# A change to a kernel

A Trainium2 kernel in raw Bass. Each change is traced through the code before it is run; then its result is given, and at the end why.

## The inputs

The reference program's inputs, by name, type and shape:

~~~text
L0_attn_x: float32 [16, 256, 128]
L0_attn_Wq: float32 [128, 128]
L0_attn_bq: float32 [128]
L0_attn_Wk: float32 [128, 128]
L0_attn_bk: float32 [128]
L0_attn_Wv: float32 [128, 128]
L0_attn_bv: float32 [128]
L0_attn_Wo: float32 [128, 128]
L0_attn_bo: float32 [128]
L0_ffn_norm1_w: float32 [128]
L0_ffn_norm2_w: float32 [128]
L0_ffn_wq: float32 [128, 128]
L0_ffn_wk: float32 [128, 128]
L0_ffn_wv: float32 [128, 128]
L0_ffn_wo: float32 [128, 128]
L0_ffn_router_w: float32 [128, 8]
L0_ffn_sh_gate: float32 [128, 256]
L0_ffn_sh_up: float32 [128, 256]
L0_ffn_sh_down: float32 [256, 128]
L0_ffn_e_gate: float32 [8, 128, 256]
L0_ffn_e_up: float32 [8, 128, 256]
L0_ffn_e_down: float32 [8, 256, 128]
L1_attn_W: float32 [400, 128]
L1_ffn_router_w: float32 [8, 128]
L1_ffn_router_b: float32 [8]
L1_ffn_experts_inter: float32 [7, 128, 512]
L1_ffn_experts_out: float32 [7, 512, 128]
~~~

## The kernel

This version passes the check below. Parts that the changes do not touch are left out, as marked.

~~~python
from contextlib import ExitStack
import concourse.bass as bass
from concourse import mybir
import numpy as np
F32 = mybir.dt.float32
F16 = mybir.dt.float16
BF16 = mybir.dt.bfloat16
I32 = mybir.dt.int32
U32 = mybir.dt.uint32
ALU = mybir.AluOpType
ACT = mybir.ActivationFunctionType
AX = mybir.AxisListType
ds = bass.ds
P = 128
NB, S, D = 16, 256, 128
NT = NB * S
NTILE = NT // P
TC = S // P
H, DH = 16, 8
NG, NJ = 4, 4
NE = 8
# ... lines 22 to 26 left out
SCALE = float(DH) ** -0.5
MASKED = -1e30
LIFT = 64
C_IDENT = 0
C_TRI = 128
C_LATE = 384
C_AFTER = 512
C_COL = C_AFTER + P
K_QUERY, K_KEY = 0, 1
C_PRI = C_COL + 2
# ... lines 37 to 43 stand in the diff
    c[:, C_IDENT:C_IDENT + P] = np.eye(P)
    c[:, C_TRI:C_TRI + P] = p[:, None] <= p[None, :]
    c[:, C_TRI + P:C_TRI + 2 * P] = 1.0
    c[:, C_LATE:C_LATE + P] = np.where(p[:, None] > p[None, :], MASKED, 0.0)
    c[:, C_AFTER:C_AFTER + P] = p[:, None] > p[None, :]
    r = p % 32
# ... lines 50 to 58 stand in the diff
        return
    eng.wait_ge(sem, b * per + k)
class Link:
    def __init__(self, eng, sem, per, b):
        self.eng, self.sem, self.per, self.b, self.k = eng, sem, per, b, 0
# ... lines 64 to 67 left out
        self.eng.wait_ge(self.sem, self.b * self.per + self.k)
    def also(self, ins):
        self.k += 1
        ins.then_inc(self.sem, 1)
    def skip_to(self, k):
# ... lines 73 to 83 stand in the diff
        self.mask = sb("mask", c8, BF16)
# ... lines 85 to 96 stand in the diff
        pri = cst[:, C_PRI:C_PRI + NE].unsqueeze(1).to_broadcast([P, n, NE])
        if k == 0:
            lk(dve.tensor_reduce(one, logits, AX.X, ALU.max))
# ... lines 100 to 127 stand in the diff
    taken = list(held)
    def clear():
        nc.clear_and_free_semaphores(taken)
        nc.all_engine_barrier()
    def take(name):
# ... lines 133 to 136 left out
SOFT_STEPS = 2 * NB
SHIFT_LAST = 31
# ... lines 139 to 141 left out
SOFT_AT = {"T": -43, "QK": -37, "V": -31, "PR": 46, "MXb": 2, "OTb": 29, "MXa": -8, "YT": 43, "OTa": 22}
def soft_layers(nc, X, XB, cst, QK, Vx, weights, experts, split, arriving, w, cstb, dram):
    NU, NS, NPT = H // 2, H, 8
    NPART, LIFT_FROM = 3 * (NE + 1), 4
    STEPS = range(-3, SOFT_STEPS + 2)
    with ExitStack() as ctx:
        take = semaphores(nc, ctx, arriving.semaphores)
        def sb(name, shape, dt):
            return ctx.enter_context(nc.sbuf_tensor(f"{name}S", shape, dt))
        def pb(name, shape, dt):
            return ctx.enter_context(nc.psum_tensor(f"{name}S", shape, dt))
        def sem(name):
            return take(f"{name}S")
# ... lines 155 to 210 left out
        def held_before(name, t):
            ring = BANK_B if name in BANK_B else BANK_A
            place = 24 * t + SOFT_AT[name]
# ... lines 214 to 218 left out
        def reach(eng, sem, count):
            if count > 0:
                eng.wait_ge(sem, count)
# ... lines 222 to 265 left out
        def _(pool):
# ... lines 267 to 283 left out
            def split_low(t):
                whole, halves = part_of(t)
                pool.wait_ge(s_high, t - LIFT_FROM + 1)
                pool.tensor_tensor(halves[1], whole, halves[0], ALU.subtract).then_inc(s_split, 1)
# ... lines 288 to 298 left out
            def late_weights(k):
                flat, norm, route0 = arriving.flat, arriving.norm, arriving.route0
# ... lines 301 to 305 left out
                elif k == 3:
                    pool.tensor_scalar(route0[:], route0[:], float(LIFT), None, ALU.mult).then_inc(s_late, 1)
# ... lines 308 to 314 left out
                elif k == 6:
                    pool.tensor_copy(cstb[:, 0:P], cst[:, C_IDENT:C_IDENT + P]).then_inc(s_late, 1)
# ... lines 317 to 330 left out
        def _(act):
# ... lines 332 to 344 left out
            def high(t):
                reach(act, full["QK"], t + 1)
                ps = bank("QK").rearrange("p (a s) -> p a s", a=2)
# ... lines 348 to 360 left out
            def lift(t):
                whole, halves = part_of(t)
# ... lines 363 to 365 left out
            def split_high(t):
                whole, halves = part_of(t)
# ... lines 368 to 404 left out
        def _(dve):
# ... lines 406 to 423 left out
            def low(t):
                dve.wait_ge(s_hi, t + 1)
                ps = bank("QK").rearrange("p (a s) -> p a s", a=2)
# ... lines 427 to 446 left out
            def take_out(t):
                kind, b = t // NB, t % NB
                dve.wait_ge(full["PR"], t + 1)
                ps = bank("PR")[:, 0:TC * D].rearrange("p (c d) -> p c d", c=TC)
# ... lines 451 to 467 left out
            def largest(t, n):
# ... lines 469 to 472 left out
                at = 2 * (2 * (u % 2) + n % 2) + u // 2 % 2
# ... lines 474 to 494 left out
        def _(pe):
            ident = cst[:, C_IDENT:C_IDENT + P]
            def bank_free(name, t):
                at = held_before(name, t)
# ... lines 499 to 550 left out
            def both_scores(t, u):
# ... lines 552 to 557 left out
                for k in range(2):
# ... lines 559 to 565 left out
                    for c in range(TC):
                        rows = slice(c * P, (c + 1) * P)
                        cols = slice(c * S, (c + 1) * S)
                        if has(t + 1):
                            part = slice(band, band + SHIFT_LAST)
                            scored = pe.matmul(score_ps[:, k, cols], QK[part, new, g, 0, rows], QK[part, new, g, 1, :],
                                               start=True, stop=True)
                        if has(t):
                            part = slice(other, other + 32)
# ... lines 575 to 624 left out
POWER_AT = {"T": -14, "CS": -7, "QK": -13, "V": -10, "OT0": 14, "OT2": 13, "OT1": 15, "RT": 32, "RL": 33}
MULT_BY_DVE = ()
def power_layer(nc, X, cst, cstb, QK, Vx, w, Y, chosen, router, bias, yd, wi, wo, dram):
    NU, NE, NA, NW, WD, WU = H // 2, 4, 4, 12, 4 * P, 6 * P
    EXPERTS, EARLY = 8, (NB - 2) * TC
    STEPS = range(-3, NB + 5)
    AWAKE, AGAIN = {("T", 0): 24, ("QK", 0): 3, ("V", 0): 5, ("CS", 0): 4, ("QK", 1): 3, ("V", 1): 5, "scores": 6}, 2
    with ExitStack() as ctx:
        take = semaphores(nc, ctx)
        def sb(name, shape, dt):
            return ctx.enter_context(nc.sbuf_tensor(f"{name}P", shape, dt))
        def pb(name, banks):
            return ctx.enter_context(nc.psum_tensor(f"{name}P", [P, banks, 512], F32))
        def sem(name):
            return take(f"{name}P")
# ... lines 640 to 677 left out
        s_zero = sem("s_zero")
# ... lines 679 to 711 left out
        s_choose = sem("s_choose")
        s_odds = sem("s_odds")
# ... lines 714 to 717 left out
        def held_before(name, t):
            order = list(POWER_AT)
            ring = POWER_B if name in POWER_B else POWER_A
            at = (NU * t + POWER_AT[name], order.index(name))
# ... lines 722 to 724 left out
        def reach(eng, sem, count):
            if count > 0:
                eng.wait_ge(sem, count)
# ... lines 728 to 749 left out
        def _(sp):
# ... lines 751 to 758 left out
            def spread_decays(t):
                reach(sp, s_decay, NU * (t - 1))
                reach(sp, s_m, 96 * t)
                for k, (done, count) in enumerate(((s_part, t + 1), (s_rest, 2 * t + 1), (s_rest, 2 * t + 2))):
                    sp.wait_ge(done, count)
                    for role in range(2):
                        sp.dma_start(M[3 * role + k:P:32, t % 2, :, role, :], parts[:, k, :]).then_inc(s_m, 16)
            rows = yd.rearrange("(t p) d -> p t d", p=P)
            def store(t):
                sp.wait_ge(s_Y, t + 1)
                part = slice(t * TC, t * TC + TC)
                sp.dma_start(rows[:, part, 0:D], Y[:, part, :]).then_inc(s_stored, 16)
            sp.wait_ge(s_zero, 5)
# ... lines 772 to 783 left out
            sp.wait_ge(s_stored, 16 * NB)
            sp.wait_ge(s_w, 16 * EXPERTS)
        @block.gpsimd
        def _(pool):
            pool.memset(eps[:, 0:1], EPS_POW).then_inc(s_zero, 1)
            pool.memset(eps[:, 1:2], EPS_LN).then_inc(s_zero, 1)
            def fixed_rows():
                for role, at in enumerate((K_QUERY, K_KEY)):
                    pool.tensor_copy(M[:, :, :, role, :].rearrange("p a g s -> p (a g) s"),
                                     cst[:, C_COL + at:C_COL + at + 1].unsqueeze(2).to_broadcast([P, 2 * NG, S]))\
                        .then_inc(s_zero, 1)
                pool.memset(Vk[:], 0.0).then_inc(s_zero, 1)
            def normalized(t, c):
# ... lines 797 to 799 left out
                pool.tensor_scalar(y[:, c, :], batch_rows(t)[c], mv[:, c, 0:1], rs[:, c:c + 1],
                                   ALU.subtract, ALU.mult).then_inc(s_y, 1)
            def normalized_out(t, c):
# ... lines 803 to 805 left out
                pool.tensor_scalar(tmp[:, c, :], yn[:, c, :], pmv[:, c, 0:1], prs[:, c:c + 1],
                                   ALU.subtract, ALU.mult).then_inc(s_tmp, 1)
# ... lines 808 to 811 left out
            for t in STEPS:
                for u in range(NU):
                    n = NU * t + u - 2
                    if 0 <= n < NU * NB and n % NU not in MULT_BY_DVE:
# ... lines 816 to 829 left out
        def _(act):
# ... lines 831 to 838 left out
            def values(t):
                reach(act, full["V"], t + 1)
                reach(act, free["V"], t)
                wide = bank("V").rearrange("p (c s) -> p c s", c=TC)
                act.activation(ge[:], wide[:, :, D:D + H], ACT.Abs).then_inc(s_ge, 1)
                reach(act, s_pv, NG * (t - 2))
                act.activation(Vx[:, t % 3, :, :, 0:DH], wide[:, :, 0:D].rearrange("p c (h d) -> p c h d", d=DH),
                               ACT.Copy).then_inc(s_ge, 1)
            def softplus(t):
                act.wait_ge(s_ge, 4 * t + 2)
                act.activation(ge[:], ge[:], ACT.Exp, scale=-1.0).then_inc(s_ge, 1)
# ... lines 850 to 854 left out
            def in_root(t):
# ... lines 856 to 859 left out
                act.activation(rs[:], lv[:, 0, :], ACT.Exp, scale=-0.5).then_inc(s_rs, 1)
            def out_root(t):
# ... lines 862 to 865 left out
                act.activation(prs[:], lv[:, 1, :], ACT.Exp, scale=-0.5).then_inc(s_prs, 1)
            def factors(t):
                reach(act, full["CS"], t + 1)
                reach(act, s_yn, t - 2)
                act.activation(fac[:, t % 3, :, :], bank("CS")[:, S:S + 2 * H].rearrange("p (a h) -> p a h", a=2),
                               ACT.Exp).then_inc(s_fac, 1)
            def route_root(t):
# ... lines 873 to 876 left out
                act.activation(rrs[:], rlv[:], ACT.Exp, scale=-0.5).then_inc(s_rrs, 1)
# ... lines 878 to 880 left out
                    last = act.activation(Y[:, t * TC + c, :], batch_rows(t)[c], ACT.Identity, bias=rnm[:, c:c + 1],
                                          scale=rrs[:, c:c + 1])
                last.then_inc(s_Y, 1)
            def route_turned(t):
                act.wait_ge(full["RT"], t + 1)
# ... lines 886 to 894 stand in the diff
                act.activation(PT[:, n % NW, :], A[:, n % NA, :], ACT.Square, bias=eps[:, 0:1]).then_inc(s_sq, 1)
            act.preload_act_table_set("natural_log_exp_and_others")
            act.wait_ge(s_zero, 2)
            for t in STEPS:
                for u in range(NU):
                    n = NU * t + u
                    if has(t):
                        act.wait_ge(s_decay, n + 1)
                        weighted(act, n - NE)
                        act.activation(E[:, n % NE, :], decay_ps[:, n % 2, :], ACT.Exp).then_inc(s_taken, 1)
                    if 0 <= n - 1 < NU * NB:
# ... lines 906 to 923 left out
                        route_root(t - 3)
                    if u == 7 and has(t - 3):
                        route_norm(t - 3)
                    if u == 1 and has(t - 4):
# ... lines 928 to 933 stand in the diff
                reach(dve, s_y, 2 * t)
                for c in range(TC):
                    dve.bn_stats(stats[:, c, :], batch_rows(t)[c]).then_inc(s_ln, 1)
                for c in range(TC):
                    dve.wait_ge(s_ln, 4 * t + c + 1)
                    dve.bn_aggr(mv[:, c, :], stats[:, c, :]).then_inc(s_ln, 1)
            def low(t):
                dve.wait_ge(s_hi, t + 1)
                dve.tensor_tensor(HL[:, t % 3, 1:4:2, :], bank("QK").rearrange("p (a s) -> p a s", a=2),
                                  HL[:, t % 3, 0:3:2, :], ALU.subtract).then_inc(free["QK"], 1)
            def log_gates(t):
# ... lines 945 to 947 left out
                dve.scalar_tensor_tensor(lg[:], x, 0.0, ge[:], ALU.min, ALU.subtract).then_inc(free["V"], 1)
            def decay_rows(t):
                dve.wait_ge(s_part, t + 1)
                reach(dve, s_m, 96 * t)
                dve.tensor_tensor(rest[:], bank("CS")[0:H, 0:S], parts[:, 0, :], ALU.subtract).then_inc(free["CS"], 1)
# ... lines 953 to 955 left out
                dve.tensor_tensor(parts[:, 2, :], rest[:], parts[:, 1, :], ALU.subtract).then_inc(s_rest, 1)
# ... lines 957 to 960 left out
            def far_keys(t):
                dve.wait_ge(s_fac, t + 1)
                dve.wait_ge(s_ge, 4 * t + 2)
                if t == 0:
                    dve.wait_ge(s_zero, 5)
                reach(dve, s_pv, NG * (t - 2))
                dve.tensor_tensor(Vk[:, t % 3, :, 0:DH + 1], Vx[:, t % 3, 0, :, 0:DH + 1],
                                  fac[:, t % 3, 0, :].unsqueeze(2).to_broadcast([P, H, DH + 1]), ALU.mult)\
# ... lines 969 to 971 left out
            def far_sums(t):
                dve.wait_ge(full["OT2"], t + 1)
                reach(dve, s_yn, t)
                dve.tensor_tensor(far[:], turned("OT2")[:, :, 0:DH + 1],
                                  fac[:, t % 3, 1, :].unsqueeze(2).to_broadcast([P, H, DH + 1]), ALU.mult)\
                   .then_inc(free["OT2"], 1)
            def divide(t, c, v, done):
                dve.reciprocal(rc[:, c, :], v[:, :, DH]).then_inc(s_rc, 1)
                dve.wait_ge(s_rc, 2 * t + c + 1)
                dve.tensor_tensor(yn[:, c, :].rearrange("p (h d) -> p h d", d=DH), v[:, :, 0:DH],
                                  rc[:, c, :].unsqueeze(2).to_broadcast([P, H, DH]), ALU.mult).then_inc(done, 1)
# ... lines 983 to 1008 left out
            def route_shift(t):
                dve.wait_ge(s_rrs, 2 * t + 2)
                dve.scalar_tensor_tensor(rnm[:], rmv[:, :, 0], -1.0, rrs[:], ALU.mult, ALU.mult).then_inc(s_rnm, 1)
            choosing = Link(dve, s_choose, 0, 0)
# ... lines 1013 to 1018 stand in the diff
            def take_logits(t):
                dve.wait_ge(full["RL"], t + 1)
                dve.tensor_tensor(chosen.logits[:, t * TC:t * TC + TC, :],
                                  bank("RL")[:, S:S + TC * 8].rearrange("p (c e) -> p c e", c=TC),
                                  bias[:].unsqueeze(1).to_broadcast([P, TC, 8]), ALU.add).then_inc(free["RL"], 1)
            for t in STEPS:
                for u in range(NU):
# ... lines 1026 to 1039 left out
                    if 0 <= n - 2 < NU * NB and (n - 2) % NU in MULT_BY_DVE:
# ... lines 1041 to 1065 left out
                    if 0 <= NU * (t - NB - 1) + u - 2 < chosen.COUNT:
                        choose(NU * (t - NB - 1) + u - 2)
            dve.wait_ge(free["RL"], NB)
        @block.tensor
        def _(pe):
            ident = cst[:, C_IDENT:C_IDENT + P]
# ... lines 1072 to 1076 left out
            def project(t):
                pe.wait_ge(free["T"], t + 1)
                for k, name in enumerate(("wq", "wk")):
# ... lines 1080 to 1086 left out
            def cumulate(t):
                pe.wait_ge(free["V"], t + 1)
                pe.matmul(bank("CS")[0:H, 0:S], lg[:, 0, :], cst[:, C_TRI:C_TRI + S], start=True, stop=False)
                pe.matmul(bank("CS")[0:H, P:S], lg[:, 1, :], cst[:, C_TRI:C_TRI + P], start=False, stop=True)
# ... lines 1091 to 1125 left out
            def near_blocks(n):
# ... lines 1127 to 1131 left out
                for k in range(2):
                    g = 2 * (u // NJ) + k
                    for c in range(TC):
                        rows = slice(c * P, (c + 1) * P)
# ... lines 1136 to 1171 left out
            for t in STEPS:
                for u in range(NU):
# ... lines 1174 to 1179 left out
                    for name, place in POWER_AT.items():
# ... lines 1181 to 1183 left out
                        at = held_before(name, b)
                        if t < 0:
                            keep_awake(AWAKE.get((name, b), 0))
                        if at is not None:
                            pe.wait_ge(free[at[0]], at[1] + 1)
# ... lines 1189 to 1213 left out
        self.flat = sb("flat", [P, 3, D], F32)
# ... lines 1215 to 1222 left out
def load_weights(nc, cst, arriving, X, QK, Vx, w, weights, dram):
    with ExitStack() as ctx:
        take = semaphores(nc, ctx)
        def sem(name):
            return take(name)
        names = ["wq0", "wk0", "wv0", "wo0", "wq2", "wk2", "wv2"]
        rows = ctx.enter_context(nc.sbuf_tensor("rows", [P, len(names), D], F32))
# ... lines 1230 to 1234 left out
        ones = ctx.enter_context(nc.sbuf_tensor("ones", [NJ, NG, S], F16))
# ... lines 1236 to 1238 left out
        s_zero = sem("s_zero")
# ... lines 1240 to 1243 left out
        block = ctx.enter_context(nc.Block())
        @block.sync
        def _(sp):
            for k, src in enumerate([dram["L0_attn_Wq"], dram["L0_attn_Wk"], dram["L0_attn_Wv"], dram["L0_attn_Wo"]]):
                sp.dma_start(rows[:, k, :], src).then_inc(s_rows, 16)
            xt = dram["L0_attn_x"].rearrange("b (c p) d -> p (b c) d", p=P)
            for k, (at, to) in enumerate(zip(arriving.CHUNKS, arriving.CHUNKS[1:])):
                sp.dma_start(X[:, at:to, :], xt[:, at:to, :]).then_inc(arriving.s_x[k], 16)
                if k == 0:
                    sp.dma_start(rows[:, 4:7, :], dram["L1_attn_W"][0:3 * D, :].rearrange("(a p) d -> p a d", a=3))\
                        .then_inc(s_rows, 16)
            for k, name in enumerate(["L0_ffn_wq", "L0_ffn_wk", "L0_ffn_wv"]):
                sp.dma_start(arriving.flat[:, k, :], dram[name]).then_inc(arriving.s_flat, 16)
# ... lines 1257 to 1262 left out
        def _(act):
# ... lines 1264 to 1270 left out
            act.wait_ge(s_zero, 2)
            for k in range(3):
                act.dma_start(QK[SHIFT_LAST:P:32, k, :, 1, :], ones[:]).then_inc(s_one, 16)
            act.wait_ge(s_one, 48)
        @block.gpsimd
        def _(pool):
            pool.memset(QK[:].rearrange("p a g k s -> p (a g k s)").bitcast(F32), 0.0).then_inc(s_zero, 1)
            pool.memset(ones[:], 1.0).then_inc(s_zero, 1)
            pool.memset(Vx[:], 0.0).then_inc(s_zero, 1)
            pool.wait_ge(s_zero, 3)
            pool.memset(Vx[:, :, :, :, DH:DH + 1], 1.0).then_inc(s_zero, 1)
        @block.tensor
        def _(pe):
            pe.wait_ge(s_rows, 128)
            for k in range(len(names)):
                pe.transpose(turned[:, k, 0:P], rows[:, k, :], cst[:, 0:P]).then_inc(s_turned, 1)
# ... lines 1287 to 1289 left out
            pe.matmul(turned[:, 0, 0:D], cst[0:1, C_TRI + P:C_TRI + 2 * P], bias_o[:], start=False, stop=True)\
              .then_inc(s_out, 1)
            pe.matmul(turned[:, 1, 0:NE], cst[0:1, C_TRI + P:C_TRI + 2 * P], bias_r[:], start=True, stop=True)\
              .then_inc(s_out, 1)
        @block.vector
        def _(dve):
            for k, name in enumerate(("wq", "wk", "wv", "wo")):
# ... lines 1297 to 1299 left out
            dve.tensor_scalar(spread_v[:], cst[:, C_TRI + P:C_TRI + 2 * P], bias_v[:, 0:1], None, ALU.mult)\
# ... lines 1301 to 1310 left out
            dve.tensor_copy(weights[2]["wv"][:, D:D + H].rearrange("p (j a k) -> p a j k", j=NJ, a=2),
                            turned[:, 7, 0:H].rearrange("p (a j k) -> p a j k", j=NJ, a=2))
            dve.tensor_copy(w["router1"][:], turned[:, 7, H:H + NE])
            dve.wait_ge(s_out, 1)
            dve.tensor_copy(weights[0]["bo"][:], turned[:, 0, 0:D])
# ... lines 1316 to 1348 stand in the diff
        in_row = sb("in_row", [P, 2 * T, P], BF16)
        in_tile = sb("in_tile", [P, 2 * T, NSLOT], BF16)
        found = sb("found", [P, 2 * T, 2, NSLOT], BF16)
        who = sb("who", [P, 2, NSLOT])
        empty = sb("empty", [P, NSLOT])
# ... lines 1354 to 1418 stand in the diff
               dve.tensor_scalar(pick[:, :, 1], who[:, 0, :], T + 0.5, None, ALU.is_gt),
               dve.scalar_tensor_tensor(number[:], who[:, 0, :], float(P), who[:, 1, :], ALU.mult, ALU.add))
            lk(dve.scalar_tensor_tensor(to[:, 0, :], number[:], -float(P), empty[:], ALU.add, ALU.add))
            lk(dve.tensor_tensor(to[:, 1, :], to[:, 0, :], late[:], ALU.add))
# ... lines 1423 to 1438 stand in the diff
                    act.wait_ge(s_row, t - 1)
                act.activation(off[:, t % 2, :], cst[:, C_Q:C_Q + P], ACT.Abs, bias=away[:, t:t + 1]).then_inc(s_off, 1)
                act.wait_ge(s_off, t + 1)
                act.activation(in_row[:, t, :], off[:, t % 2, :], ACT.Relu, scale=-1.0, bias=1.0).then_inc(s_row, 1)
        @block.sync
        def _(sp):
            sp.wait_ge(s_zero, 1)
# ... lines 1446 to 1470 stand in the diff
BEYOND = 1 << 20
def gated_layer(nc, X, XB, cst, cstb, split, norm, router):
    NBLK, TB, EX, FC = 8, 4, NE + 1, F0 // P
    NQ = EX * FC
# ... lines 1475 to 1477 left out
    with ExitStack() as ctx:
        take = semaphores(nc, ctx)
        def sb(name, shape, dt=F32):
            return ctx.enter_context(nc.sbuf_tensor(f"g{name}", shape, dt))
        def sem(name):
            return take(f"g{name}")
# ... lines 1484 to 1492 left out
        c8 = [P, TB, NE]
        lg = sb("lg", c8)
        pr = sb("pr", c8)
        p2 = sb("p2", c8)
        sc = sb("sc", c8)
        th = sb("th", c8)
        odds = sb("odds", c8)
        sel = sb("sel", [P, 2, TB, NE])
        m = sb("m", [P, 2, TB])
        one = sb("one", [P, TB])
        two = sb("two", [P, TB])
# ... lines 1504 to 1515 left out
        gate_ps = ctx.enter_context(nc.psum_tensor("gate_ps", [P, 2, 512], F32))
        up_ps = ctx.enter_context(nc.psum_tensor("up_ps", [P, 3, 512], F32))
        down_ps = ctx.enter_context(nc.psum_tensor("down_ps", [P, 2, 512], F32))
        turn_ps = ctx.enter_context(nc.psum_tensor("gturn_ps", [P, 512], F32))
# ... lines 1520 to 1542 left out
        block = ctx.enter_context(nc.Block())
        ROUTE, SHIFTED, SPREAD_OF = 27, 3, 22
        def has(t):
            return 0 <= t < NBLK
        def reach(eng, sem, count):
            if count > 0:
                eng.wait_ge(sem, count)
# ... lines 1550 to 1552 left out
        def _(pool):
# ... lines 1554 to 1563 left out
            def low(n):
                e, c = unit(n)
                pool.wait_ge(s_high, n + 1)
                pool.tensor_tensor(hid[:, n // FC % NHID, 1, c, :], prod[:, n % NPROD, :], hid[:, n // FC % NHID, 0, c, :],
                                   ALU.subtract).then_inc(s_hid, 1)
# ... lines 1569 to 1638 left out
        def _(act):
# ... lines 1640 to 1649 left out
            def tanh_of_logits(t):
                act.wait_ge(s_route, ROUTE * t + SHIFTED)
                act.activation(th[:], pr[:], ACT.Tanh, scale=0.5).then_inc(s_tanh, 1)
            def tanh_of_spread(t):
                act.wait_ge(s_route, ROUTE * t + SPREAD_OF)
                act.activation(two[:], one[:], ACT.Tanh, scale=0.5).then_inc(s_tanh, 1)
# ... lines 1656 to 1684 left out
        def _(dve):
            def wide(ap):
                return ap.unsqueeze(2).to_broadcast(c8)
# ... lines 1688 to 1694 left out
            def in_low(t):
                dve.wait_ge(s_hi, t + 1)
                dve.scalar_tensor_tensor(hT[:, t % 2, 1, :], turn_ps[:], norm[:, 0:1], hT[:, t % 2, 0, :],
                                         ALU.mult, ALU.subtract).then_inc(s_lo, 1)
            def route(t, part):
                pri = cst[:, C_PRI:C_PRI + NE].unsqueeze(1).to_broadcast(c8)
# ... lines 1701 to 1805 left out
def capped_mixture(nc, idx_in, idx_out, pick, noop, xe, Y, X, cst, cstb, wi, wo, out, yd, od):
    NX, TB, FC = NE - 1, CAP // P, F1 // P
    NBLK = NTILE // TB
    with ExitStack() as ctx:
        take = semaphores(nc, ctx)
        def sb(name, shape, dt=F32):
            return ctx.enter_context(nc.sbuf_tensor(f"c{name}", shape, dt))
        def sem(name):
            return take(f"c{name}")
# ... lines 1815 to 1822 left out
        two = sb("two", [P, TB, 2])
# ... lines 1824 to 1826 left out
        ps = ctx.enter_context(nc.psum_tensor("cps", [P, 8, 512], F32))
# ... lines 1828 to 1849 left out
        def _(sp):
            sp.wait_ge(s_sent[0], 16 * TB * 4)
            sp.wait_ge(s_sent[1], 16 * TB * 3)
            rows = od.rearrange("(c t p) d -> c p t d", c=2, p=P)
# ... lines 1854 to 1863 left out
        def _(pool):
# ... lines 1865 to 1881 left out
            def residual(n):
                pool.wait_ge(s_f, n + 1)
                part = slice(TB * n, TB * n + TB)
# ... lines 1885 to 1895 left out
        def _(pe):
# ... lines 1897 to 1931 left out
            def passed(n):
# ... lines 1933 to 1936 left out
                part = Y[:, TB * n:TB * n + TB, :].rearrange("p t d -> p (t d)")
                pe.matmul(ps[:, n, :], ident, part, start=True, stop=False)
            def gathered(n):
                pe.wait_ge(s_got[n], 32)
                for c in range(2):
                    part = got[:, c, TB * n:TB * n + TB, :].rearrange("p t d -> p (t d)")
# ... lines 1943 to 1953 left out
        def _(act):
# ... lines 1955 to 1964 left out
            def root(n):
                part = slice(TB * n, TB * n + TB)
# ... lines 1967 to 1986 left out
        def _(dve):
# ... lines 1988 to 2013 left out
            def shift(n):
                dve.wait_ge(s_rs, 2 * n + 2)
                part = slice(TB * n, TB * n + TB)
# ... lines 2017 to 2028 left out
def build(nc, dram, out):
    with ExitStack() as ctx:
        def sb(name, shape, dt):
            return ctx.enter_context(nc.sbuf_tensor(name, shape, dt))
        X = sb("X", [P, NTILE, D], F32)
        XB = sb("XB", [P, NTILE, D], F32)
        cst = sb("cst", [P, C_ALL], F32)
# ... lines 2036 to 2049 left out
        QK = sb("QK", [P, 3, NG, 2, S], F16)
        with ExitStack() as c1:
            split = c1.enter_context(nc.sbuf_tensor("split", [P, 3, 2, (NE + 1) * F0], F16))
            with ExitStack() as c2:
                arriving = Arriving(nc, lambda name, shape, dt: c2.enter_context(nc.sbuf_tensor(name, shape, dt)))
# ... lines 2055 to 2058 left out
        chosen = Choice(sb)
        xe = sb("xe", [P, 3, CAP // P, D + 2], F32)
        yd = nc.dram_tensor("tokens", [NT, D + 2], F32).ap()
        od = nc.dram_tensor("expert_outputs", [2 * NT, D], F32).ap()
# ... lines 2063 to 2086 left out
~~~

## The check

Each version is built for the chip and then run in the instruction-level simulator with its race detector on. The run must end, and the outputs must be finite and agree with the reference within bounds. A version can fail by a data race, a semaphore race, a deadlock, NaN or inf, wrong values, a read of memory that it has not written, or a refusal by the build. The simulator fills memory that was never written with NaN and refuses most reads of bytes that still belong to an earlier tile.

## Change 1, to the kernel above

~~~diff
--- before.py
+++ after.py
@@ -37,7 +37,8 @@
 C_BASE = C_PRI + 8
 C_Q = C_BASE + 8
 C_P = C_Q + P
-C_ALL = C_P + 1
+C_CODE = C_P + 1
+C_ALL = C_CODE + 28
 def constant_table():
     c = np.zeros((P, C_ALL), np.float32)
     p = np.arange(P)
@@ -50,9 +51,10 @@
     c[:, C_COL + K_QUERY] = -1.0 * ((r >= 3) & (r < 6))
     c[:, C_COL + K_KEY] = r < 3
     c[:, C_PRI:C_PRI + 8] = 8 - np.arange(8)
-    c[:, C_BASE:C_BASE + 8] = np.arange(8) * 512
+    c[:, C_BASE:C_BASE + 8] = 64 * (1 + np.arange(8))
     c[:, C_Q:C_Q + P] = np.arange(P)
     c[:, C_P] = p
+    c[:, C_CODE:C_CODE + 28] = 64 * (1 + np.arange(28) // 4) + np.arange(28) % 4
     return c
 def upto(eng, sem, per, b, k):
     if isinstance(b, int) and per * b + k <= 0:
@@ -73,11 +75,12 @@
         self.k = k
         return self
 class Choice:
-    COUNT, SHIFTED = 21, 2
+    COUNT, SHIFTED, SECOND = 17, 11, 13
     def __init__(self, sb):
         c8 = [P, NTILE, NE]
         self.logits = sb("logits", c8, F32)
         self.pr = sb("pr", c8, F32)
+        self.ex = sb("ex", c8, F32)
         self.p2 = sb("p2", c8, F32)
         self.sc = sb("sc", c8, F32)
         self.sel = sb("sel", [P, 2, NTILE, NE], F32)
@@ -85,12 +88,15 @@
         self.m = sb("m", [P, 2, NTILE], F32)
         self.one = sb("one", [P, NTILE], F32)
         self.two = sb("two", [P, NTILE], F32)
+        self.gap = sb("gap", [P, NTILE], F32)
     def step(self, dve, lk, cst, part, k):
         n = part.stop - part.start
         def wide(ap):
             return ap.unsqueeze(2).to_broadcast([P, n, NE])
-        logits, pr, p2, sc = (x[:, part, :] for x in (self.logits, self.pr, self.p2, self.sc))
-        one, two = self.one[:, part], self.two[:, part]
+        def flat(ap):
+            return ap.rearrange("p t e -> p (t e)")
+        logits, pr, ex, p2, sc = (x[:, part, :] for x in (self.logits, self.pr, self.ex, self.p2, self.sc))
+        one, two, gap = self.one[:, part], self.two[:, part], self.gap[:, part]
         mask = self.mask[:, part, :]
         sel = [self.sel[:, c, part, :] for c in range(2)]
         m = [self.m[:, c, part] for c in range(2)]
@@ -100,28 +106,29 @@
         elif k == 1:
             lk(dve.tensor_tensor(pr, logits, wide(one), ALU.subtract))
         elif k == 2:
-            lk(dve.tensor_reduce(one, pr, AX.X, ALU.add))
-        elif k == 3:
-            lk(dve.reciprocal(two, one))
-        elif k == 4:
-            lk(dve.tensor_tensor(pr, pr, wide(two), ALU.mult))
-        elif k in (5, 11):
-            lk(dve.tensor_reduce(m[k // 11], p2 if k == 11 else pr, AX.X, ALU.max))
-        elif k in (6, 12):
-            lk(dve.tensor_tensor(sc, p2 if k == 12 else pr, wide(m[k // 12]), ALU.is_equal))
-        elif k in (7, 13):
+            lk(dve.scalar_tensor_tensor(sc, pr, 0.0, pri, ALU.is_equal, ALU.mult))
+        elif k in (3, 9):
+            lk(dve.tensor_reduce(two, sc, AX.X, ALU.max))
+        elif k in (4, 10):
+            lk(dve.tensor_tensor(sel[k // 10], sc, wide(two), ALU.is_equal))
+        elif k == 5:
+            lk(dve.scalar_tensor_tensor(flat(p2), flat(sel[0]), MASKED, flat(pr), ALU.mult, ALU.add))
+        elif k == 6:
+            lk(dve.tensor_reduce(gap, p2, AX.X, ALU.max))
+        elif k == 7:
+            lk(dve.tensor_tensor(sc, p2, wide(gap), ALU.is_equal))
+        elif k == 8:
             lk(dve.tensor_tensor(sc, sc, pri, ALU.mult))
-        elif k in (8, 14):
-            lk(dve.tensor_reduce(two, sc, AX.X, ALU.max))
-        elif k in (9, 15):
-            lk(dve.tensor_tensor(sel[k // 15], sc, wide(two), ALU.is_equal))
-        elif k == 10:
-            lk(dve.scalar_tensor_tensor(p2.rearrange("p t e -> p (t e)"), sel[0].rearrange("p t e -> p (t e)"), -2.0,
-                                        pr.rearrange("p t e -> p (t e)"), ALU.mult, ALU.add))
-        elif k in (16, 18):
-            lk(dve.tensor_scalar(one, m[k // 18], 0.0, None, ALU.is_gt))
-        elif k in (17, 19):
-            lk(dve.tensor_tensor(sel[k // 19], sel[k // 19], wide(one), ALU.mult))
+        elif k == 11:
+            lk(dve.tensor_reduce(one, ex, AX.X, ALU.add))
+        elif k == 12:
+            lk(dve.reciprocal(m[0], one))
+        elif k == 13:
+            lk(dve.tensor_tensor(m[1], gap, m[0], ALU.mult))
+        elif k == 14:
+            lk(dve.tensor_scalar(one, m[1], 0.0, None, ALU.is_gt))
+        elif k == 15:
+            lk(dve.tensor_tensor(sel[1], sel[1], wide(one), ALU.mult))
         else:
             lk(dve.tensor_tensor(mask, sel[0], sel[1], ALU.add))
 def semaphores(nc, ctx, held=()):
@@ -886,9 +893,11 @@
                 reach(act, full["RL"], t)
                 act.activation(YT[:], bank("RT")[:, 0:S], ACT.Copy).then_inc(free["RT"], 1)
             def odds():
-                act.wait_ge(s_choose, chosen.SHIFTED)
-                part = chosen.pr[:, 0:EARLY, :]
-                act.activation(part, part, ACT.Exp).then_inc(s_odds, 1)
+                act.wait_ge(s_choose, 2)
+                act.activation(chosen.ex[:, 0:EARLY, :], chosen.pr[:, 0:EARLY, :], ACT.Exp).then_inc(s_odds, 1)
+            def second_odds():
+                act.wait_ge(s_choose, 8)
+                act.activation(chosen.gap[:, 0:EARLY], chosen.gap[:, 0:EARLY], ACT.Exp).then_inc(s_odds, 1)
             def square(n):
                 act.wait_ge(s_abs, n + 1)
                 reach(act, s_pv, (n - NW) // 2 + 1)
@@ -928,6 +937,8 @@
                         route_turned(t - 4)
                     if t == NB + 1 and u == 5:
                         odds()
+                    if t == NB + 2 and u == 7:
+                        second_odds()
         @block.vector
         def _(dve):
             def moments(t):
@@ -1013,6 +1024,8 @@
             def choose(k):
                 if k == chosen.SHIFTED:
                     dve.wait_ge(s_odds, 1)
+                if k == chosen.SECOND:
+                    dve.wait_ge(s_odds, 2)
                 if k == 0:
                     dve.wait_ge(free["RL"], EARLY // TC)
                 chosen.step(dve, choosing, cst, slice(0, EARLY), k)
@@ -1316,33 +1329,36 @@
             dve.wait_ge(s_out, 2)
             dve.tensor_copy(w["bias1"][:], turned[:, 1, 0:NE])
 def route(nc, cst, chosen, idx_in, idx_out, pick, noop, xe, yd, od):
-    T, LATE, BY_ACT = NTILE, slice(NTILE - 2 * TC, NTILE), 14
+    T, LATE, BY_ACT, QUAD = NTILE, slice(NTILE - 2 * TC, NTILE), 17, NTILE // 4
     with ExitStack() as ctx:
         take = semaphores(nc, ctx)
         def sb(name, shape, dt=F32):
             return ctx.enter_context(nc.sbuf_tensor(f"t{name}1", shape, dt))
         def sem(name):
             return take(f"t{name}1")
-        c8 = [P, T, NE]
-        sc, sel, m, one, two, mask = chosen.sc, chosen.sel, chosen.m, chosen.one, chosen.two, chosen.mask
+        sel, m, one, two, mask = chosen.sel, chosen.m, chosen.one, chosen.two, chosen.mask
         s_v = sem("s_v")
         s_a = sem("s_a")
         s_p = sem("s_p")
         s_off = sem("s_off")
         s_row = sem("s_row")
+        s_made = sem("s_made")
         s_zero = sem("s_zero")
+        s_weight = sem("s_weight")
+        s_found = sem("s_found")
         s_clear = sem("s_clear")
         zero = sb("zero", [P, 1024])
         weight = sb("weight", [P, T, 2])
-        tri = sb("tri", [P, 2 * P], BF16)
+        ahead = sb("ahead", [P, P], BF16)
+        ones = sb("ones", [P, P], BF16)
+        base = sb("base", [P, NE], BF16)
+        pair = sb("pair", [P, QUAD - 1, 2, NE], BF16)
+        quad = sb("quad", [P, QUAD - 1, NE], BF16)
         q16 = sb("q16", [P, P], BF16)
         away = sb("away", [P, BY_ACT])
         off = sb("off", [P, 2, P])
-        ranks = sb("ranks", c8)
-        totals = sb("totals", [P, NE, T])
-        prefix = sb("prefix", [P, NE, T])
-        zeros = sb("zeros", [P, T])
-        slot = sb("slot", [P, 2, T])
+        both = sb("both", [P, 2, T, NE])
+        at = sb("at", [P, 2 * T])
         whole = sb("whole", [P, 2 * T], I32)
         part = sb("part", [P, 2, 2 * T], I32)
         place = sb("place", [P, 2, 2 * T])
@@ -1354,65 +1370,46 @@
         late = sb("late", [P, NSLOT])
         number = sb("number", [P, NSLOT])
         to = sb("to", [P, 2, NSLOT])
-        ok = sb("ok", [P, T])
-        ps = ctx.enter_context(nc.psum_tensor("tps", [P, 4, 512], F32))
+        ps = ctx.enter_context(nc.psum_tensor("tps", [P, 2, 512], F32))
         block = ctx.enter_context(nc.Block())
-        def wide(ap):
-            return ap.unsqueeze(2).to_broadcast(c8)
-        def row(at):
-            return cst[:, at:at + NE].unsqueeze(1).to_broadcast(c8)
+        HALF, FOURTH = T, T // 2
         marks = {}
         @block.vector
         def _(dve):
             lk = Link(dve, s_v, 0, 0)
             for k in range(chosen.COUNT):
                 if k == chosen.SHIFTED:
-                    marks["pr"] = lk.k
                     dve.wait_ge(s_a, 1)
+                if k == chosen.SECOND:
+                    dve.wait_ge(s_a, 2)
                 chosen.step(dve, lk, cst, LATE, k)
-            marks["mask"] = lk.k
-            dve.wait_ge(s_p, 2)
-            dve.wait_ge(s_zero, 4)
-            lk(dve.tensor_copy(totals[:], ps[:, 1, 0:T * NE].rearrange("p (t e) -> p e t", e=NE)))
-            for e in range(NE):
-                lk(dve.tensor_tensor_scan(prefix[:, e, :], totals[:, e, :], zeros[:], 0.0, ALU.add, ALU.add))
-            lk(dve.tensor_tensor(prefix[:], prefix[:], totals[:], ALU.subtract))
-            lk(dve.tensor_tensor(ranks[:], ps[:, 0, 0:T * NE].rearrange("p (t e) -> p t e", e=NE),
-                                 prefix[:].rearrange("p e t -> p t e"), ALU.add))
-            for c in range(2):
-                lk(dve.tensor_tensor(sc[:], sel[:, c, :, :], ranks[:], ALU.mult))
-                lk(dve.tensor_reduce(one[:], sc[:], AX.X, ALU.add))
-                lk(dve.tensor_tensor(sc[:], sel[:, c, :, :], row(C_BASE), ALU.mult))
-                lk(dve.tensor_reduce(two[:], sc[:], AX.X, ALU.add))
-                lk(dve.scalar_tensor_tensor(slot[:, c, :], one[:], -1.0, two[:], ALU.add, ALU.add))
-                lk(dve.tensor_scalar(ok[:], one[:], float(CAP), None, ALU.is_le))
-                lk(dve.scalar_tensor_tensor(ok[:], one[:], 1.0, ok[:], ALU.is_ge, ALU.mult))
-                lk(dve.scalar_tensor_tensor(ok[:], two[:], float(CAP * (NE - 1)), ok[:], ALU.is_lt, ALU.mult))
-                lk(dve.tensor_tensor(weight[:, :, c], ok[:], m[:, c, :], ALU.mult))
-                lk(dve.tensor_scalar(ok[:], ok[:], -float(BEYOND), float(BEYOND), ALU.mult, ALU.add))
-                lk(dve.scalar_tensor_tensor(slot[:, c, :], slot[:, c, :], 0.0, ok[:], ALU.max, ALU.add))
-            marks["weight"] = lk.k
-            lk(dve.tensor_copy(whole[:], slot[:].rearrange("p c t -> p (c t)")))
+                marks["chosen", k] = lk.k
+            dve.wait_ge(s_p, 1)
+            lk(dve.tensor_tensor(both[:].rearrange("p c t e -> p c (t e)"), sel[:].rearrange("p c t e -> p c (t e)"),
+                                 ps[:, 0, 0:T * NE].unsqueeze(1).to_broadcast([P, 2, T * NE]), ALU.mult))
+            lk(dve.tensor_reduce(at[:], both[:].rearrange("p c t e -> p (c t) e"), AX.X, ALU.add))
+            lk(dve.tensor_copy(whole[:], at[:]))
             lk(dve.tensor_scalar(part[:, 0, :], whole[:], 7, None, ALU.logical_shift_right),
                dve.tensor_scalar(part[:, 1, :], whole[:], P - 1, None, ALU.bitwise_and))
             lk(dve.tensor_copy(place[:], part[:]))
             lk(dve.tensor_scalar(away[:], place[:, 1, 0:BY_ACT], -1.0, None, ALU.mult))
             marks["away"] = lk.k
-            lk(dve.tensor_tensor(in_tile[:], cst[:, C_Q:C_Q + NSLOT].unsqueeze(1).to_broadcast([P, 2 * T, NSLOT]),
-                                 place[:, 0, :].unsqueeze(2).to_broadcast([P, 2 * T, NSLOT]), ALU.is_equal))
-            lk(dve.tensor_tensor(found[:, :, 0, :], in_tile[:],
-                                 cst[:, C_Q + 1:C_Q + 1 + 2 * T].unsqueeze(2).to_broadcast([P, 2 * T, NSLOT]),
-                                 ALU.mult),
-               dve.tensor_scalar(found[:, :, 1, :], in_tile[:], cst[:, C_P:C_P + 1], None, ALU.mult))
-            for n in range(8):
-                for t in range(max(n * T // 4, BY_ACT), (n + 1) * T // 4):
-                    lk.also(dve.tensor_scalar(in_row[:, t, :], q16[:], place[:, 1, t:t + 1], None, ALU.is_equal))
-                marks["in_row", n] = lk.k
+            for k in range(2):
+                rows = slice(k * HALF, (k + 1) * HALF)
+                lk(dve.tensor_tensor(in_tile[:, rows, :],
+                                     cst[:, C_CODE:C_CODE + NSLOT].unsqueeze(1).to_broadcast([P, HALF, NSLOT]),
+                                     place[:, 0, rows].unsqueeze(2).to_broadcast([P, HALF, NSLOT]), ALU.is_equal))
+                marks["in_tile", k] = lk.k
+            lk.also(dve.tensor_scalar(found[:, :, 1, :], in_tile[:], cst[:, C_P:C_P + 1], None, ALU.mult))
+            marks["found"] = lk.k
+            for t in range(BY_ACT, 2 * T):
+                lk.also(dve.tensor_scalar(in_row[:, t, :], q16[:], place[:, 1, t:t + 1], None, ALU.is_equal))
+                marks["in_row", t] = lk.k
             lk(dve.tensor_tensor(one[:], sel[:, 0, :, NE - 1], m[:, 0, :], ALU.mult))
             lk(dve.tensor_tensor(two[:], sel[:, 1, :, NE - 1], m[:, 1, :], ALU.mult))
             lk(dve.tensor_tensor(noop[:], one[:], two[:], ALU.add))
-            dve.wait_ge(s_p, 3)
-            lk(dve.tensor_copy(who[:].rearrange("p a n -> p (a n)"), ps[:, 3, 0:2 * NSLOT]))
+            dve.wait_ge(s_p, 2)
+            lk(dve.tensor_copy(who[:].rearrange("p a n -> p (a n)"), ps[:, 1, 0:2 * NSLOT]))
             lk(dve.tensor_scalar(empty[:], who[:, 0, :], 0.0, float(BEYOND), ALU.is_equal, ALU.mult),
                dve.tensor_scalar(late[:], who[:, 0, :], T + 0.5, -float(NT), ALU.is_gt, ALU.mult),
                dve.tensor_scalar(pick[:, :, 0], who[:, 0, :], T + 0.5, None, ALU.is_lt),
@@ -1423,16 +1420,33 @@
             lk(dve.tensor_copy(idx_out[:], to[:, 0, :]), dve.tensor_copy(idx_in[:], to[:, 1, :]))
         @block.gpsimd
         def _(pool):
+            fours = mask[:, 0:T - 4, :].rearrange("p (q a b) e -> p q a b e", a=2, b=2)
+            pool.tensor_copy(ones[:], cst[:, C_TRI + P:C_TRI + 2 * P]).then_inc(s_made, 1)
+            pool.tensor_copy(base[:], cst[:, C_BASE:C_BASE + NE]).then_inc(s_made, 1)
+            pool.tensor_tensor(ahead[:], cst[:, C_TRI:C_TRI + P], cst[:, C_IDENT:C_IDENT + P], ALU.subtract)\
+                .then_inc(s_made, 1)
+            for a in range(2):
+                pool.tensor_tensor(pair[:, :, a, :], fours[:, :, a, 0, :], fours[:, :, a, 1, :], ALU.add).then_inc(s_made, 1)
+            pool.wait_ge(s_made, 5)
+            pool.tensor_tensor(quad[:], pair[:, :, 0, :], pair[:, :, 1, :], ALU.add).then_inc(s_made, 1)
             pool.memset(zero[:], 0.0).then_inc(s_zero, 1)
-            pool.memset(zeros[:], 0.0).then_inc(s_zero, 1)
-            pool.tensor_copy(tri[:], cst[:, C_TRI:C_TRI + 2 * P]).then_inc(s_zero, 1)
             pool.tensor_copy(q16[:], cst[:, C_Q:C_Q + P]).then_inc(s_zero, 1)
+            pool.wait_ge(s_v, marks["chosen", 13])
+            pool.tensor_copy(weight[:], m[:].rearrange("p c t -> p t c")).then_inc(s_weight, 1)
+            for k in range(4):
+                pool.wait_ge(s_v, marks["in_tile", k // 2])
+                rows = slice(k * FOURTH, (k + 1) * FOURTH)
+                pool.tensor_tensor(found[:, rows, 0, :], in_tile[:, rows, :],
+                                   cst[:, C_Q + 1 + k * FOURTH:C_Q + 1 + (k + 1) * FOURTH].unsqueeze(2)
+                                   .to_broadcast([P, FOURTH, NSLOT]), ALU.mult).then_inc(s_found, 1)
             pool.memset(xe[:], 0.0).then_inc(s_zero, 1)
-            pool.wait_ge(s_zero, 5)
+            pool.wait_ge(s_zero, 3)
         @block.scalar
         def _(act):
-            act.wait_ge(s_v, marks["pr"])
-            act.activation(chosen.pr[:, LATE, :], chosen.pr[:, LATE, :], ACT.Exp).then_inc(s_a, 1)
+            act.wait_ge(s_v, marks["chosen", 1])
+            act.activation(chosen.ex[:, LATE, :], chosen.pr[:, LATE, :], ACT.Exp).then_inc(s_a, 1)
+            act.wait_ge(s_v, marks["chosen", 7])
+            act.activation(chosen.gap[:, LATE], chosen.gap[:, LATE], ACT.Exp).then_inc(s_a, 1)
             act.wait_ge(s_v, marks["away"])
             for t in range(BY_ACT):
                 if t >= 2:
@@ -1446,25 +1460,44 @@
             span = od.rearrange("(k p r) d -> k p (r d)", p=P, r=1024 // D)
             for k in range(span.shape[0]):
                 sp.dma_start(span[k], zero[:]).then_inc(s_clear, 16)
-            sp.wait_ge(s_v, marks["weight"])
+            sp.wait_ge(s_weight, 1)
             sp.dma_start(yd.rearrange("(t p) d -> p t d", p=P)[:, :, D:D + 2], weight[:]).then_inc(s_clear, 16)
             sp.wait_ge(s_clear, 16 * (span.shape[0] + 1))
         @block.tensor
         def _(pe):
-            pe.wait_ge(s_v, marks["mask"])
-            pe.wait_ge(s_zero, 3)
-            flat = mask[:].rearrange("p t e -> p (t e)")
-            pe.matmul(ps[:, 0, 0:T * NE], tri[:, 0:P], flat, start=True, stop=True).then_inc(s_p, 1)
-            pe.matmul(ps[:, 1, 0:T * NE], tri[:, P:2 * P], flat, start=True, stop=True)\
-              .then_inc(s_p, 1)
-            for t in range(2 * T):
-                if t % (T // 4) == 0:
-                    pe.wait_ge(s_v, marks["in_row", t // (T // 4)])
+            count = ps[:, 0, 0:T * NE].rearrange("p (t e) -> p t e", e=NE)
+            first = count[:, 0:T - 4, :].rearrange("p (q k) e -> p q k e", k=4)
+            early = mask[:, 0:T - 4, :].rearrange("p (q k) e -> p q k e", k=4)
+            pe.wait_ge(s_made, 2)
+            pe.matmul(count, ones[:], base[:].unsqueeze(1).to_broadcast([P, T, NE]), start=True, stop=False)
+            pe.wait_ge(s_made, 3)
+            pe.matmul(count[:, 0:T - 4, :], ahead[:], mask[:, 0:T - 4, :], start=False, stop=False)
+            for k in (1, 3):
+                pe.matmul(first[:, :, k, :], ones[:], early[:, :, k - 1, :], start=False, stop=False)
+            pe.wait_ge(s_made, 6)
+            for k in (2, 3):
+                pe.matmul(first[:, :, k, :], ones[:], pair[:, :, 0, :], start=False, stop=False)
+            for q in range(QUAD - 1):
+                n = T - 4 * (q + 1)
+                pe.matmul(count[:, T - n:T, :], ones[:], quad[:, q, :].unsqueeze(1).to_broadcast([P, n, NE]),
+                          start=False, stop=False)
+            pe.wait_ge(s_v, marks["chosen", chosen.COUNT - 1])
+            for t in range(T - 4, T - 1):
+                n = T - 1 - t
+                pe.matmul(count[:, T - n:T, :], ones[:], mask[:, t, :].unsqueeze(1).to_broadcast([P, n, NE]),
+                          start=False, stop=False)
+            pe.matmul(count[:, T - 4:T, :], ahead[:], mask[:, T - 4:T, :], start=False, stop=True).then_inc(s_p, 1)
+            begun = BY_ACT - -(-(2 * T - BY_ACT) // 4)
+            order = list(range(begun))
+            for t in range(BY_ACT, 2 * T, 4):
+                order += list(range(t, min(t + 4, 2 * T))) + [begun + (t - BY_ACT) // 4]
+            for n, t in enumerate(order):
+                pe.wait_ge(s_v, marks["found"] if t < BY_ACT else marks["in_row", t])
+                pe.wait_ge(s_found, t // FOURTH + 1)
                 if t < BY_ACT:
                     pe.wait_ge(s_row, t + 1)
-                last = pe.matmul(ps[:, 3, 0:2 * NSLOT], in_row[:, t, :],
-                                 found[:, t, :, :].rearrange("p a n -> p (a n)"),
-                                 start=(t == 0), stop=(t == 2 * T - 1))
+                last = pe.matmul(ps[:, 1, 0:2 * NSLOT], in_row[:, t, :],
+                                 found[:, t, :, :].rearrange("p a n -> p (a n)"), start=(n == 0), stop=(n == 2 * T - 1))
             last.then_inc(s_p, 1)
 CAP = NT // NE
 NSLOT = CAP * (NE - 1) // P
~~~

### Trace

1. The hunks in order.
   - Constants: `C_BASE` becomes 64·(1+e). A new `C_CODE` of 28 columns holds 64·(1+n//4)+n%4. `C_ALL` grows by 28.
   - `Choice`: 17 steps, `SHIFTED` 11, `SECOND` 13, new buffers `ex` and `gap`, and a rewritten top-2.
   - `power_layer` on ScalarE: `odds` writes `ex`, and `second_odds` exponentiates `gap`. Both increment `s_odds`.
   - `power_layer` on VectorE: a second `s_odds` wait in `choose`.
   - `route` header: new `s_made`, `s_weight`, `s_found`, and new `ahead`, `ones`, `base`, `pair`, `quad`, `both`, `at`. `tps` shrinks from four banks to two.
   - `route` VectorE: rank arithmetic is replaced by one product and one reduce. The `in_tile`, `found` and `in_row` steps are rearranged.
   - `route` GpSimd: builds the new operands, `zero`, `q16`, `weight`, part of `found`, and `xe`.
   - `route` ScalarE, SP and TensorE: new waits. TensorE forms the ranks by accumulation in bank 0 and the slot search in bank 1.

2. Values of the new code. `CAP` = 4096/8 = 512 and `NSLOT` = 28. `base` goes through an all-ones matmul over 128 partitions, so it gives 8192·(1+e); 64 to 512 are exact in BF16. `ahead` is `C_TRI` minus identity, so p < q and ranks start at 0. Then `whole >> 7` is 64·(1+e)+rank//128. Expert 0 rank 5 gives 64, matching code column 0. Expert 6 rank 511 gives 451, matching column 27. Rank 512 gives remainder 4, which no code has. Expert 7 starts at 512, beyond the largest code 451. An unselected second choice gives 0. Overflow therefore drops out without the old `ok`.

3. Prefix sums in `count`, with T = 32 and `QUAD` = 8. Inside a group of four, k=1 adds tile 0, k=2 adds `pair[...,0]`, and k=3 adds tile 2 plus `pair[...,0]`. For q=0, n=28 and the columns are tiles 4..31; for q=6, n=4 and tiles 28..31. The late loop runs t=28..30 with n=3,2,1. Each tile gets every earlier tile once. `start=True` sits only on the first matmul, over all 256 columns of bank 0, which is the accumulation rule the Trainium skill's PSUM page states.

4. Choice steps. k=2 compares `pr` with 0 and weights by `pri`; k=4 makes `sel[0]`; k=5 masks it with -1e30; k=6 fills `gap`; k=10 makes `sel[1]`; k=11 sums `ex`; k=12 to 15 form the weights; k=16 the mask. The top probability is exp(0)/sum, so `m[0]` = 1/sum is right. Does ScalarE overwrite `gap` while k=7 reads it? `act.wait_ge(s_choose, 8)` needs k=0..7 complete, and k=8 to 12 do not touch `gap`. In `route` the same order comes from `marks["chosen", 7]` and `s_a` 2. Closed. `pri` in `scalar_tensor_tensor` has two free dimensions; the printed `log_gates` writes `lg[:]`, also of two free dimensions.

5. Could `choose(13)` lock against ScalarE? k=13 is called at t=NB+2, u=7, and `second_odds` is issued at the same t and u, needing only k=7 from t=NB+2, u=1. `route_norm(t-3)` sits just before it on ScalarE. VectorE's place for the matching `route_shift` is left out, so only that `choose` comes last in its u iteration can be said. The printed lines show no cycle.

6. TensorE's search order. 2T−17 = 47 and ceil(47/4) = 12, so `begun` = 5. The list has 5+47+12 = 64 entries. For t<17 it waits `found` and `s_row`; for t≥17 the `in_row` mark lies after `found`. `s_found` needs t//16+1, and GpSimd makes four increments. Bank 1 is read after `s_p` 2, bank 0 after `s_p` 1. Closed.

7. GpSimd's `s_made`: `ones`, `base`, `ahead`, two `pair` writes, then `wait_ge(s_made, 5)` and `quad`. Each core runs its share in order and completion needs all eight, so 2, 3 and 6 name the operands TensorE reads. `weight` is copied after k=13 and SP waits `s_weight` 1. SP's `wait_ge(s_zero, 1)` still names `zero`, now the first `s_zero` increment.

8. Waits removed with the old VectorE block: `dve.wait_ge(s_p, 2)` became `s_p, 1`, and `dve.wait_ge(s_zero, 4)` is gone. The old count of 4 covered `zero`, `zeros`, `tri` and `q16`. `zeros` and `tri` no longer exist, but `q16` does: `pool.tensor_copy(q16[:], cst[:, C_Q:C_Q + P]).then_inc(s_zero, 1)`, now the second `s_zero` increment. VectorE still reads it 47 times: `dve.tensor_scalar(in_row[:, t, :], q16[:], place[:, 1, t:t + 1], ...)` for t=17..63.

9. Does another chain order that write before the read? VectorE's waits before t=17 are its own `s_v`, `s_a` 1 and 2, and `s_p` 1. `s_a` comes from ScalarE, which waits only on `s_v` before its two `s_a` increments. `s_p` 1 comes from TensorE, which waits `s_made` up to 6 and `s_v`. The sixth `s_made` is `quad`, and GpSimd issues it before `zero` and before `q16`, so it says nothing about them. `s_found` and `s_weight` follow `q16` on GpSimd, but only TensorE and SP wait on them. TensorE's `s_found` waits come after `s_p` 1, and VectorE's `s_p` 2 wait comes after the `in_row` loop. `s_zero` is waited on by SP and, at the end, by GpSimd itself. No path leads from the `q16` write to VectorE.

10. Could timing or engine order close it? The Trainium skill's overview says engines run unsynchronized and meet only through semaphores. GpSimd may well finish `q16` early, so values would probably be right, but the write in SBUF and the reads remain unordered, and a race detector judges by order.

11. Remaining accesses. `found[..., 0]` by GpSimd and `found[..., 1]` by VectorE are disjoint. `route`'s SBUF loses `ranks`, `totals`, `prefix`, `tri` and others against about 3 KiB added, so it shrinks; `Choice` grows by little over 1 KiB.

12. Weighing. The arithmetic, the accumulation and the other new semaphores hold. The one fault is `q16`, whose wait went with `s_zero, 4`; it exists on every schedule as an unordered write and read between GpSimd and VectorE. The forecast is a data race on `q16`.

Verdict before the run: it fails with a data race (chance of passing: 4 in 100).

### Result

The version failed with a data race.

~~~text
RaceCondition: Single-core race (core 0)
READ(tq161) without proper synchronization with prior op WRITE(tq161) which is Pool instruction #619, but this READ is only synchronized with Pool instructions through #617.
Prior Instruction I-25590 :  PL TensorCopy out=[dt.bfloat16@tq161_set:[[128, 128], [1, 128]]] in=[dt.float32@cst_set+658:[[815, 128], [1, 128]]]  update:S[ts_zero1]++1
Current Instruction I-25511 : DVE TensorScalarPtr out=[dt.bfloat16@tin_row1_set+2176:[[8192, 128], [1, 128]]] in=[dt.bfloat16@tq161_set:[[128, 128], [1, 128]], dt.float32@tplace1_set+81:[[128, 128], [1, 1]]] op0=AluOpType.is_equal reverse0=False op1=AluOpType.bypass reverse1=False apply_transpose=False is_tensor_scalar_addr=False is_scalar_tensor_tensor=False is_tensor_tensor_scan=False negate_second_output=False  update:S[ts_v1]++1
~~~

## Trying a fix

Steps 8 and 9 found it: Pool #619 is the `q16` copy (`tq161`), and the VectorE `in_row` read is ordered only through #617, consistent with `quad`. A repair must supply VectorE a wait on the second `s_zero` increment; before the `in_row` loop covers all 47 reads.

~~~diff
--- before.py
+++ after.py
@@ -1403,4 +1403,5 @@
             lk.also(dve.tensor_scalar(found[:, :, 1, :], in_tile[:], cst[:, C_P:C_P + 1], None, ALU.mult))
             marks["found"] = lk.k
+            dve.wait_ge(s_zero, 2)
             for t in range(BY_ACT, 2 * T):
                 lk.also(dve.tensor_scalar(in_row[:, t, :], q16[:], place[:, 1, t:t + 1], None, ALU.is_equal))
~~~

Count 2 on `s_zero` covers `zero` and `q16`; the uncounted `xe` increment follows both on GpSimd, as it followed the old count of 4. GpSimd issues both before its first `s_v` wait, and its `s_made` wait needs only its own work, so no cycle arises. What remains is a second fault hidden behind this stop, in the new waits or in lines left out; the traced arithmetic and orders make that unlikely. Chance of passing: 90 in 100.

The patched version passed the check.

The run confirms that the one added wait removes the race in the simulator; the patched version was not run on a chip. It is a cure: `dve.wait_ge(s_zero, 2)` names the `zero` and `q16` writes and stands before all the reads of `q16`. It keeps every part of the change; VectorE gives up only starting this loop before those two writes are done. The try's "must" is too strict: the `q16` copy placed before `quad` would, by step 7, also be ordered before VectorE's `s_p` 1 wait, through `s_made` 6; that version was not run.

## Why change 1 failed

The deciding rule is the Trainium skill's overview: engines run in parallel and meet only through semaphores, and unsynced access to the same memory is a real hazard. Before the change, the fourth increment of `s_zero`, which VectorE awaited, was the `q16` copy itself.

A chip can therefore read an old `q16` and build wrong `in_row` tiles. GpSimd's early start may hide it; not run.

The trace in hindsight. Steps 8 and 9 decided it: the removed `s_zero` wait, then the check that `s_made` 6, `s_found`, `s_weight` and `s_p` give no path.

Step 4 is false in "k=12 to 15 form the weights": k=12 writes `m[0]` and k=13 writes `m[1]`. k=14 makes a flag and k=15 masks `sel[1]`, which is why `weight` may be copied after k=13.

Step 5 rested on left-out VectorE lines. The patched version, which differs from the failing one by one wait, settles that doubt in the simulator, along with the rank sums and the search order. Step 10's "values would probably be right" is a guess, not run.

To carry over. When a change removes a wait, list each buffer whose accesses it ordered and find, for every pair that still conflicts, another path of order between them. A wait on an earlier instruction of the same producer does not cover a later one.
